# A change to a kernel

A Trainium2 kernel in raw Bass. Each change is traced through the code before it is run; then its result is given, and at the end why.

## The inputs

From the reference program:

~~~python
kernel_name = 'mk_conv_seq_d2_conv_nchw512_101b3e'
~~~

The reference program's inputs, by name, type and shape:

~~~text
x: float32 [8, 512, 32, 32]
L0_conv_gn_w: float32 [512]
L0_conv_gn_b: float32 [512]
L0_conv_qkv_w: float32 [1536, 512]
L0_conv_qkv_b: float32 [1536]
L0_conv_proj_w: float32 [512, 512]
L0_conv_proj_b: float32 [512]
L1_conv_wq: float32 [512, 512]
L1_conv_wk: float32 [512, 512]
L1_conv_wv: float32 [512, 512]
L1_conv_wo: float32 [512, 512]
L1_conv_ln_w: float32 [512]
L1_conv_ln_b: float32 [512]
~~~

## The kernel

This version passes the check below. Parts that the changes do not touch are left out, as marked.

~~~python
from contextlib import ExitStack
from dataclasses import dataclass
import numpy as np
import concourse.bass as bass
from concourse import mybir
ALU = mybir.AluOpType
ACT = mybir.ActivationFunctionType
F32 = mybir.dt.float32
F32R = mybir.dt.float32r
AX_X = mybir.AxisListType.X
P = 128
HALF = 512
BATCH, C, N = 8, 512, 1024
CT = C // P
NT = N // P
HEADS, HD = 8, 64
PAIRS = HEADS // 2
GROUP = C // 32
GN_EPS = 1e-5
ATT_SCALE = HD ** -0.5
class Count:
    def __init__(self, keys, step=1):
        self.value = {k: (n + 1) * step for n, k in enumerate(keys)}
        assert len(self.value) == len(keys)
    def __call__(self, key):
        return self.value[key]
ALL_HEADS, ALL_PAIRS = BATCH * HEADS, BATCH * PAIRS
STEPS = NT
TILES = ALL_HEADS * STEPS
# ... lines 30 to 50 stand in the diff
        if kind == 0 and g > 0:
            o = [("o", b0 - 1, t, i) for t in range(CT) for i in range(2)]
            for s in range(7):
                put(b, 1 + s, o[s])
            put(a + 2, 0, o[7])
# ... lines 56 to 74 stand in the diff
    return "vqko".index(piece[0]) * PAIRS + piece[-1] % PAIRS
PIECES = list(dict.fromkeys(piece_of(u) for u in UNIT_ORDER if u[0] in "vkqo" and u[0] != "vt"))
W_SLOTS = 2
FRESH = [m for m, piece in enumerate(PIECES) if piece_index(piece) not in map(piece_index, PIECES[:m])]
EARLY = 5
V_ORDER = [u for u in UNIT_ORDER if u[0] == "v"]
V_BEFORE = {u: w[1:] for w, u in zip(V_ORDER, V_ORDER[1:])}
def last_unit(piece):
    return (*piece, 1)
AHEAD = 3
def max_tile(h, s):
    if s < AHEAD:
        return h, NT - AHEAD + s
    return (h + 1, s - AHEAD) if h + 1 < ALL_HEADS else None
def before(h, s):
    return (h, s - 1) if s else (h - 1, STEPS - 1)
BANKS = 3
READ_BEHIND = dict(m=12, k=18, q=18, v=12, vt=18, o=14, g=10)
FREE_STEPS = {(h, s) for h in range(ALL_HEADS) for s in range(STEPS) if max_tile(h, s) and (h, s) not in PARTS}
POOL_PAIR = (1, 2)
def bank_events():
    at, begin, end = 0, {}, {}
    def take(e, columns):
        nonlocal at
        begin.setdefault(e, at)
        at += columns
        end[e] = at
    for u in PROLOGUE:
        take(u, 12)
    for h in range(ALL_HEADS):
        for s in range(STEPS):
            at += 6
            if (h, s) in FREE_STEPS:
                take(("m", *max_tile(h, s)), 2)
            else:
                at += 2
            for u, parts in PARTS.get((h, s), []):
                take(u, {"g": 1, "vt": 2}.get(u[0], 12 * len(parts) // len(UNIT_PARTS)))
            at += 4
    for u in EPILOGUE:
        take(u, 12)
    return begin, end
def assign_banks():
    begin, end = bank_events()
    lives = [[] for _ in range(BANKS)]
    for e in begin:
        if e[0] == "m":
            for i in POOL_PAIR:
                lives[i].append(e)
    def read(e):
        return end[e] + READ_BEHIND[e[0]]
    def clash(e, w):
        if begin[e] < end[w] and begin[w] < end[e]:
            return 1000
        return max(0, min(read(e), read(w)) - max(begin[e], begin[w]))
    bank, had = {}, {}
    for e in begin:
        if e[0] != "m":
            near = [[w for w in lives[i] if abs(begin[w] - begin[e]) < 100] for i in range(BANKS)]
            i = min(range(BANKS), key=lambda i: (sum(clash(e, w) for w in near[i]), i not in POOL_PAIR,
                                                 max([read(w) for w in near[i] if begin[w] < begin[e]], default=0)))
            bank[e] = i
            lives[i].append(e)
    for e in begin:
        where = POOL_PAIR if e[0] == "m" else (bank[e],)
        had[e] = [max((w for w in lives[i] if begin[w] < begin[e]), key=begin.get, default=None) for i in where]
    return bank, had
BANK, HAD_BANK = assign_banks()
def q_slot(h):
    return h % 3
def k_slot(h):
    return h % 4
@dataclass
class FirstLayer:
    ctx: ExitStack
    programs: dict
    shared: dict
    signals: dict
FIRST = []
def attention_layer(nc, x, w_pieces, bias_half, bias_v, bias_o, gn_wb, x1, consts):
    ident, gmat, s_const = consts
    ctx, places = ExitStack(), ExitStack()
    def sb(name, shape, dt=F32):
        return places.enter_context(nc.sbuf_tensor(name, shape, dt))
    def sem(name):
        return ctx.enter_context(nc.semaphore(name))
    wh = sb("w_high", [P, W_SLOTS, CT * P], F32R)
    wl = sb("w_low", [P, W_SLOTS, CT * P], F32R)
    xs = sb("x_tiles", [P, CT, N])
    hh = sb("h_high", [P, CT, N], F32R)
    hl = sb("h_low", [P, CT, N], F32R)
    k1 = sb("k_high_low", [P, 4, N], F32R)
    k2 = sb("k_high_one", [P, 4, N], F32R)
    q1 = sb("q_high_high", [P, 3, N], F32R)
    q2 = sb("q_low_max", [P, 3, N], F32R)
    v1 = sb("v_high", [P, 2, NT, 3, HD], F32R)
    v2 = sb("v_low", [P, 2, NT, 3, HD], F32R)
    ph = sb("p_high", [P, 2, N], F32R)
    pl = sb("p_low", [P, 2, N], F32R)
    p_full = sb("p_full", [P, 2, N])
    nd = sb("num_den", [P, 2, N])
    on = sb("o_normed", [P, N])
    oh = sb("o_high", [P, PAIRS, N], F32R)
    ol = sb("o_low", [P, PAIRS, N], F32R)
    v32 = sb("v_full", [P, HALF])
    sb("spare_small", [P, 2, 2, NT])
    mtop = sb("row_max_top", [P, 2, NT], F32R)
    bh = sb("bias_qk", [HD, 3 * HEADS])
    par = sb("columns", [P, 4, CT])
    bv, bo, gn_w, gn_b = (par[:, i, :] for i in range(4))
    bst = sb("bn_parts", [P, 2, 6])
    mv = sb("mean_var", [P, CT, 2])
    carry = sb("carry", [P, 1])
    gs = sb("gn_small", [P, 9, CT])
    dcol = sb("den_columns", [P, 2, NT])
    rcol = sb("rec_columns", [P, 2, NT])
    rrow = nc.dram_tensor("rec_rows", [2, N], F32).ap()
    w_split = nc.dram_tensor("w_split", [4 * PAIRS, 2, P, CT * P], F32).ap()
    tiles = ctx.enter_context(nc.psum_tensor("tiles", [P, 4, N], F32))
    ring, pv = tiles[:, 0:2, :], tiles[:, 2, HALF:N]
    banks = [tiles[:, 2, 0:HALF], tiles[:, 3, 0:HALF], tiles[:, 3, HALF:N]]
    raw2 = xs[:, :, :].rearrange("p c n -> p (c n)").rearrange("p (w m o) -> p w m o", w=2, m=CT)
    wv_p, wo_p = (t[:, :, :].rearrange("p c n -> p (c n)").rearrange("p (a m o) -> p a m o", a=2, m=CT)
                  for t in (hh, hl))
    s_unit, s_sc, s_max, s_phu, s_plu = (sem(n) for n in ("s_unit", "s_sc", "s_max", "s_phu", "s_plu"))
    s_ph, s_p32, s_kqh, s_v32, s_vh, s_nd, s_oh, s_hh, s_rawh = (
        sem(n) for n in ("s_ph", "s_p32", "s_kqh", "s_v32", "s_vh", "s_nd", "s_oh", "s_hh", "s_rawh"))
    s_mrow = [sem(f"s_mrow{i}") for i in range(2)]
# ... lines 203 to 209 stand in the diff
    s_raw2, s_raw2h, s_raw2l = sem("s_prod_raw"), sem("s_prod_high"), sem("s_prod_low")
    s_w = [sem(f"s_w{i}") for i in range(W_SLOTS)]
    s_twin = {(kind, i): sem(f"s_twin_{kind}{i}") for kind in "kq" for i in range(2)}
    s_dcol, s_rrow, s_rb = ([sem(f"{n}{a}") for a in range(2)] for n in ("s_dcol", "s_rrow", "s_rb"))
    s_xin = [sem(f"s_xin{i}") for i in range(CT)]
    s_xout = [sem(f"s_xout{i}") for i in range(CT)]
    s_par = sem("s_par")
    unit = Count(UNIT_ORDER)
    kq = Count([u for u in UNIT_ORDER if u[0] in ("k", "q")])
    vv = Count([u for u in UNIT_ORDER if u[0] == "v"])
    vt = Count([u for u in UNIT_ORDER if u[0] == "vt"])
    oo = Count([u for u in UNIT_ORDER if u[0] == "o"])
    bn2 = Count([(b, t, i) for b in range(BATCH) for t in range(CT) for i in range(2)])
    bt = Count([(b, t) for b in range(BATCH) for t in range(CT)])
    gst = Count([(b, w) for b in range(BATCH) for w in ("dev", "mean", "sq", "esum", "var", "ws", "bs")])
    in_turn = []
    for b in range(BATCH):
        in_turn += ([("r", b - 2)] if b > 1 else []) + [("x", b)]
    xin = Count(in_turn + [("r", BATCH - 2), ("r", BATCH - 1)], 16)
    xout = Count(list(range(BATCH)), 16)
    def fill_of(u):
        return banks[BANK[u]]
    def maxima(h, i):
        return h * NT + i + 1
    def max_place(h, s):
        return tiles[:, 3, :] if (h, s) in FREE_STEPS else ring[:, (h * STEPS + s + 1) % 2, :]
    h32 = Count([(0, 0)] + [(b, t) for b in range(1, BATCH) for t in range(CT)])
    def place(w):
        if w < W_SLOTS:
            return on[:, w * HALF:(w + 1) * HALF], wh[:, w, :], wl[:, w, :]
        if w < EARLY:
            a, cols = (w - W_SLOTS) // 2, slice((w % 2) * HALF, (w % 2 + 1) * HALF)
            return nd[:, a, cols], ph[:, a, cols], pl[:, a, cols]
        i = (w - EARLY) % 2
        return (xs[:, 2 * i, 0:HALF], xs[:, 2 * i, HALF:N].bitcast(F32R), xs[:, 2 * i + 1, 0:HALF].bitcast(F32R))
    def place_use(w):
        return (w, 1) if w < EARLY else (EARLY + (w - EARLY) % 2, (w - EARLY) // 2 + 1)
    def tensor(pe, then):
        mm = nc.tensor.matmul
        def fill_free(u):
            for w in HAD_BANK[u]:
                if w is not None:
                    bank_read(w)
        def bank_read(w):
            if w[0] == "m":
                pe.wait_ge(s_mx, maxima(*w[1:]))
            elif w[0] == "g":
                pe.wait_ge(s_gst, gst((w[1], "mean" if w[2] == 0 else "var")))
            elif w[0] == "v":
                pe.wait_ge(s_v32, vv(w))
            elif w[0] == "vt":
                pe.wait_ge(s_vl, vt(w))
            elif w[0] == "o":
                pe.wait_ge(s_x1, oo(w))
# ... lines 264 to 269 stand in the diff
            slot = m % W_SLOTS
            high, low = (oh, ol) if u[0] == "o" else (hh, hl)
            if 0 in parts:
                if m < W_SLOTS:
                    pe.wait_ge(s_rawh, m + 1)
                    pe.wait_ge(s_rawl, m + 1)
                else:
                    pe.wait_ge(s_w[slot], 32 * (m // W_SLOTS))
                if u[0] == "o":
                    pe.wait_ge(s_ol, PAIRS * (u[1] + 1))
# ... lines 280 to 286 stand in the diff
                w1, w2 = wh[:, slot, c * P:(c + 1) * P], wl[:, slot, c * P:(c + 1) * P]
# ... lines 288 to 294 stand in the diff
            fill_free(u)
            pe.wait_ge(s_v32, vv(("v", u[1], u[2])))
            for j in range(NT // 2):
                last = nc.tensor.transpose(fill[:, j * P:(j + 1) * P], v32[:, j * P:(j + 1) * P], ident[:, :])
            last.then_inc(s_unit, 1)
        def group_sums(u):
            fill = fill_of(u)
            fill_free(u)
            if u[2] == 0:
                pe.wait_ge(s_mv, bt((u[1], CT - 1)))
                src = mv[:, :, 0]
            else:
                pe.wait_ge(s_gst, gst((u[1], "esum")))
                src = gs[:, 3, :]
            mm(fill[:, 0:CT], gmat[:, :], src, start=True, stop=True).then_inc(s_unit, 1)
        def unit_work(u, parts=UNIT_PARTS):
            if u[0] == "g":
                group_sums(u)
            elif u[0] == "vt":
                turn_v(u)
            else:
                project(u, parts)
        def max_products(h, i, out):
            first = (i // 4) * HALF + i % 4
            for n in range(2):
                last = mm(out[:, n * HALF:(n + 1) * HALF], q1[:, q_slot(h), first:first + HALF - 3:4],
                          k1[:, k_slot(h), n * HALF:(n + 1) * HALF], start=True, stop=True)
            last.then_inc(s_max, 1)
        def take_first_max(i):
            if i % 4 == 0:
                pe.wait_ge(s_kqh, kq(("q", 0, i // 4)))
                pe.wait_ge(s_twin["q", i // 4], 32)
                pe.wait_ge(s_kql, kq(("k", 0, 1)))
            if i > 1:
                pe.wait_ge(s_mx, i - 1)
            max_products(0, i, ring[:, i % 2, :])
        def take_max(h, i, at):
            g = h // 2
            if h % 2 == 0 and i == 0:
                pe.wait_ge(s_kql, kq(("k", g, 1)))
            if h % 2 == 0 and i % 4 == 0:
                pe.wait_ge(s_kqh, kq(("q", g, i // 4)))
                pe.wait_ge(s_twin["q", i // 4], 32 * (g + 1))
            t = at[0] * STEPS + at[1]
            if at in FREE_STEPS:
                fill_free(("m", h, i))
            elif t > 0:
# ... lines 342 to 344 left out
            max_products(h, i, max_place(*at))
        def scores(h, s):
            t, wk, wq = h * STEPS + s, k_slot(h), q_slot(h)
# ... lines 348 to 361 left out
            for n in range(2):
                mm(out[:, n * HALF:(n + 1) * HALF], k1[:, wk, keys[n]], q1[:, wq, queries], start=True, stop=False)
            if s % 4 == 0:
                pe.wait_ge(s_mrow[s // 4], 16 * (h + 1))
            for n in range(2):
                last = mm(out[:, n * HALF:(n + 1) * HALF], k2[0:HD + 1, wk, keys[n]], q2[0:HD + 1, wq, queries],
                          start=False, stop=True)
            last.then_inc(s_sc, 1)
        def weights_of(v, t, n):
            h, j = t // STEPS, 2 * (t % 4) + n
            return v[:, (h // 2) % 2, j, h % 2:h % 2 + 2, :].rearrange("p a d -> p (a d)")
        def weigh_high(t):
            if t % 4 == 0 and t > 0:
                pe.wait_ge(s_nd, t // 4)
            if t % (2 * STEPS) == 0:
                pe.wait_ge(s_vl, vt(("vt", t // (2 * STEPS), 1)))
            pe.wait_ge(s_ph, t + 1)
            for n in range(2):
                p = ph[:, t % 2, n * HALF:(n + 1) * HALF]
                mm(pv[:, :], weights_of(v1, t, n), p, start=(t % 4 == 0 and n == 0), stop=False)
                last = mm(pv[:, :], weights_of(v2, t, n), p, start=False, stop=False)
            last.then_inc(s_phu, 1)
        def weigh_low(t):
            pe.wait_ge(s_pl, t + 1)
            for n in range(2):
                last = mm(pv[:, :], weights_of(v1, t, n), pl[:, t % 2, n * HALF:(n + 1) * HALF],
                          start=False, stop=(t % 4 == 3 and n == 1))
            last.then_inc(s_plu, 1)
        def step(h, s):
            t = h * STEPS + s
# ... lines 392 to 397 left out
            for u, parts in PARTS.get((h, s), []):
                unit_work(u, parts)
# ... lines 400 to 410 left out
        for h in range(ALL_HEADS):
            for s in range(STEPS):
                step(h, s)
# ... lines 414 to 416 left out
        def last_output(t, out):
# ... lines 418 to 420 left out
            pe.wait_ge(s_ol, ALL_PAIRS)
            pe.wait_ge(s_oh, ALL_PAIRS)
            for i in range(2):
                cols = slice(i * HALF, (i + 1) * HALF)
                for c in range(CT):
# ... lines 426 to 428 left out
                    last = mm(out[:, cols], w2, oh[:, c, cols], start=False, stop=(c == CT - 1))
                last.then_inc(s_unit, 1)
        then(pe, last_output)
    def scalar(act, then):
# ... lines 433 to 441 left out
            act.wait_ge(s_sc, t + 1)
            if t > 1:
                act.wait_ge(s_phu, t - 1)
            nc.scalar.activation(ph[:, r, :], ring[:, r, :], ACT.Exp, scale=ATT_SCALE).then_inc(s_ph, 1)
            if t > 1:
                act.wait_ge(s_pl, t - 1)
            nc.scalar.activation(p_full[:, r, :], ring[:, r, :], ACT.Exp, scale=ATT_SCALE).then_inc(s_p32, 1)
        def product_high(n):
            to, m = (wv_p, wo_p)[n // CT], n % CT
            if n == 0:
                act.wait_ge(s_unit, unit(last_unit(("v", ALL_PAIRS - 1))))
            act.wait_ge(s_raw2, 16 * (n // CT + 1))
            nc.scalar.activation(to[:, 0, m, :], raw2[:, n // CT, m, :], ACT.Copy).then_inc(s_raw2h, 1)
        def numer_denom(t):
            h, i = t // STEPS, (t % STEPS) // 4
            act.wait_ge(s_plu, t + 1)
            if i == 0 and h > 1:
                act.wait_ge(s_on, h - 1)
            nc.scalar.activation(nd[:, h % 2, i * HALF:(i + 1) * HALF], pv[:, :], ACT.Copy).then_inc(s_nd, 1)
        def kq_high(u):
            kind, n, i = u
            fill = fill_of(u)
            act.wait_ge(s_unit, unit(u))
            cols = slice(i * HALF, (i + 1) * HALF)
            for a in range(2):
                h = 2 * n + a
                if kind == "q" and h > 2:
                    act.wait_ge(s_sc, (h - 3) * STEPS + 4 * (i + 1))
                bias = (HEADS if kind == "k" else 0) + h % HEADS
                to = q1[0:HD, q_slot(h), cols] if kind == "q" else k1[0:HD, k_slot(h), cols]
                last = nc.scalar.activation(to, fill[a * HD:(a + 1) * HD, :], ACT.Identity,
                                            bias=bh[:, bias:bias + 1])
            last.then_inc(s_kqh, 1)
        def v_full(u):
            p = u[1] % PAIRS
            act.wait_ge(s_unit, unit(u))
            if vv(u) > 1:
                act.wait_ge(s_unit, unit(("vt", *V_BEFORE[u])))
            nc.scalar.activation(v32[:, :], fill_of(u)[:, :], ACT.Identity, bias=bv[:, p:p + 1]).then_inc(s_v32, 1)
        def v_high(u):
            n, i = u[1], u[2]
            act.wait_ge(s_unit, unit(u))
            nc.scalar.activation(v1[:, n % 2, 4 * i:4 * i + 4, 0:3:2, :],
                                 fill_of(u)[:, :].rearrange("p (j a d) -> p j a d", j=4, a=2),
                                 ACT.Copy).then_inc(s_vh, 1)
        def normed_full(b, t):
            act.wait_ge(s_gab, b + 1)
# ... lines 489 to 495 stand in the diff
            else:
                act.wait_ge(s_h32, h32((b, t)))
            nc.scalar.activation(hh[:, t, :], xs[:, t, :], ACT.Copy).then_inc(s_hh, 1)
        def o_high(g):
            act.wait_ge(s_on, 2 * g + 2)
            nc.scalar.activation(oh[:, g % PAIRS, :], on[:, :], ACT.Copy).then_inc(s_oh, 1)
        def unit_high(u):
            if u[0] in ("k", "q"):
                kq_high(u)
            elif u[0] == "v":
                v_full(u)
            elif u[0] == "vt":
                v_high(u)
        def step(h, s):
            t = h * STEPS + s
# ... lines 511 to 525 stand in the diff
                split_high(t + EARLY)
            if h == ALL_HEADS - 2:
                product_high(s)
        for w in range(EARLY):
            split_high(w)
        act.wait_ge(s_par, 16 * 4)
        normed_full(0, 0)
        for t in range(CT):
            normed_high(0, t)
        for u in PROLOGUE:
            unit_high(u)
        for w in range(W_SLOTS, EARLY):
            act.wait_ge(s_split[w], 32)
        for h in range(ALL_HEADS):
            for s in range(STEPS):
                step(h, s)
        numer_denom(TILES - 1)
        then(act, lambda: o_high(ALL_PAIRS - 1))
    def vector(dve, then):
        stt, tt = nc.vector.scalar_tensor_tensor, nc.vector.tensor_tensor
        def split_low(w):
            raw, high, low = place(w)
            dve.wait_ge(s_rawh, w + 1)
            tt(low, raw, high.bitcast(F32), ALU.subtract).then_inc(s_rawl, 1)
        def reduce_first_max(i):
            dve.wait_ge(s_max, i + 1)
            nc.vector.reduce_max(mtop[:, 0, i:i + 1], ring[:, i % 2, :], AX_X).then_inc(s_mx, 1)
        def normed_first(t):
            nc.vector.tensor_scalar(xs[:, t, :], xs[:, t, :], gs[:, 6, t:t + 1], gs[:, 7, t:t + 1], ALU.mult,
                                    ALU.add).then_inc(s_f32, 1)
        def reduce_max(h, i, at):
            dve.wait_ge(s_max, maxima(h, i))
            if h > 1:
                dve.wait_ge(s_mrow[i // 4], 16 * (h - 1))
            nc.vector.reduce_max(mtop[:, h % 2, i:i + 1], max_place(*at), AX_X).then_inc(s_mx, 1)
        def p_low(t):
            r = t % 2
            dve.wait_ge(s_p32, t + 1)
            if t > 1:
                dve.wait_ge(s_plu, t - 1)
            tt(pl[:, r, :], p_full[:, r, :], ph[:, r, :].bitcast(F32), ALU.subtract).then_inc(s_pl, 1)
        def kq_low(u):
            kind, n, i = u
            fill = fill_of(u)
            dve.wait_ge(s_kqh, kq(u))
            cols = slice(i * HALF, (i + 1) * HALF)
            for a in range(2):
                h = 2 * n + a
                bias = (HEADS if kind == "k" else 0) + h % HEADS
                w = q_slot(h) if kind == "q" else k_slot(h)
                to = q2[0:HD] if kind == "q" else k1[HD:P]
                high = q1[0:HD] if kind == "q" else k1[0:HD]
                last = stt(out=to[:, w, cols], in0=fill[a * HD:(a + 1) * HD, :],
                           scalar=bh[:, bias:bias + 1], in1=high[:, w, cols].bitcast(F32),
                           op0=ALU.add, op1=ALU.subtract)
            last.then_inc(s_kql, 1)
        def v_low(u):
            n, i = u[1], u[2]
            dve.wait_ge(s_vh, vt(u))
            js = slice(4 * i, 4 * i + 4)
            tt(v2[:, n % 2, js, 0:3:2, :], fill_of(u)[:, :].rearrange("p (j a d) -> p j a d", j=4, a=2),
               v1[:, n % 2, js, 0:3:2, :].bitcast(F32), ALU.subtract).then_inc(s_vl, 1)
# ... lines 588 to 615 left out
            dve.wait_ge(s_unit, unit(("g", b, 1)))
            nc.vector.tensor_scalar(gs[:, 4, :], fill[:, 0:CT], GN_EPS, None, ALU.add).then_inc(s_gst, 1)
        def group_scale(b):
            dve.wait_ge(s_rstd, b + 1)
            tt(gs[:, 6, :], gs[:, 5, :], gn_w, ALU.mult).then_inc(s_gst, 1)
            dve.wait_ge(s_gst, gst((b, "ws")))
            tt(gs[:, 2, :], gs[:, 8, :], gs[:, 6, :], ALU.mult).then_inc(s_gst, 1)
            dve.wait_ge(s_gst, gst((b, "bs")))
            tt(gs[:, 7, :], gn_b, gs[:, 2, :], ALU.subtract).then_inc(s_gab, 1)
        def unit_low(u):
            if u[0] in ("k", "q"):
                kq_low(u)
            elif u[0] == "vt":
                v_low(u)
            elif u[0] == "o":
                residual(u)
            elif u[0] == "g" and u[2] == 0:
                group_deviation(u[1])
            elif u[0] == "g":
                variance_out(u[1])
        def tile_stats(b, t):
            dve.wait_ge(s_xin[t], xin(("x", b)))
            if t > 0:
                dve.wait_ge(s_mv, bt((b, t - 1)))
            for i in range(2):
                nc.vector.bn_stats(bst[:, i, :], xs[:, t, i * HALF:(i + 1) * HALF]).then_inc(s_bn, 1)
            dve.wait_ge(s_bn, bn2((b, t, 1)))
            nc.vector.memset(carry[:, :], 0.0)
            nc.vector.bn_aggr(mv[:, t, :], bst[:, :, :].rearrange("p a s -> p (a s)")).then_inc(s_mv, 1)
        def normed_low(b, t):
            dve.wait_ge(s_hh, bt((b, t)))
            tt(hl[:, t, :], xs[:, t, :], hh[:, t, :].bitcast(F32), ALU.subtract).then_inc(s_hl, 1)
        def o_low(g):
            dve.wait_ge(s_on, 2 * g + 2)
            dve.wait_ge(s_oh, g + 1)
            tt(ol[:, g % PAIRS, :], on[:, :], oh[:, g % PAIRS, :].bitcast(F32), ALU.subtract).then_inc(s_ol, 1)
        def reciprocal(h):
            a = h % 2
            dve.wait_ge(s_dcol[a], 16 * (h // 2 + 1))
            nc.vector.reciprocal(rcol[:, a, :], dcol[:, a, :]).then_inc(s_rec, 1)
        def step(h, s):
            t = h * STEPS + s
            b = h // HEADS + 1
            block = max_tile(h, s)
            if t > 0:
                p_low(t - 1)
                for u in UNITS.get(before(h, s), []):
                    unit_low(u)
# ... lines 664 to 678 stand in the diff
            if t > 0 and t - 1 + EARLY < len(FRESH):
                split_low(t - 1 + EARLY)
            if t - 1 >= (ALL_HEADS - 2) * STEPS and t - 1 < (ALL_HEADS - 1) * STEPS:
                product_low((t - 1) % STEPS)
        nc.vector.memset(gs[:, 0, :], -0.5).then_inc(s_dset, 1)
        for t in range(CT):
            tile_stats(0, t)
        group_deviation(0)
        for w in range(W_SLOTS):
            split_low(w)
        variance_out(0)
        for w in range(W_SLOTS, EARLY):
            split_low(w)
        dve.wait_ge(s_par, 16 * 4)
        group_scale(0)
        dve.wait_ge(s_gab, 1)
        for t in range(1, CT):
            normed_first(t)
        for t in range(CT):
            normed_low(0, t)
        for u in PROLOGUE[2:6]:
            unit_low(u)
        for i in range(5):
            reduce_first_max(i)
        for u in PROLOGUE[6:]:
            unit_low(u)
        for w in range(W_SLOTS, EARLY):
            dve.wait_ge(s_split[w], 32)
        for h in range(ALL_HEADS):
            for s in range(STEPS):
                step(h, s)
        p_low(TILES - 1)
        reciprocal(ALL_HEADS - 1)
        then(dve, lambda: o_low(ALL_PAIRS - 1), last_residual)
    def gpsimd(pool, then):
        def normalise(h):
            a = h % 2
            rows = slice(a * HD, (a + 1) * HD)
# ... lines 717 to 728 stand in the diff
        nc.gpsimd.memset(v2[:, :, :, 1, :].bitcast(F32), 0.0).then_inc(s_pset, 1)
        pool.wait_ge(s_pset, 2)
        nc.gpsimd.memset(k2[HD:HD + 1, :, :].bitcast(F32), -1.0).then_inc(s_pset, 1)
        pool.wait_ge(s_pset, 3)
        pool.wait_ge(s_dset, 1)
# ... lines 734 to 740 stand in the diff
        then(pool)
    def sync(sp, early, then, raw4):
        def load_raw(w):
            i, use = place_use(w)
            if w >= EARLY:
                sp.wait_ge(s_hl, bt((0, CT - 1)))
            if use > 1:
                sp.wait_ge(s_rawl, w - 1)
            sp.dma_start(place(w)[0], w_pieces[piece_index(PIECES[FRESH[w]])]).then_inc(s_raw[i], 16)
        def store_split(w):
            _, high, low = place(w)
            to = w_split[piece_index(PIECES[FRESH[w]])]
            sp.wait_ge(s_rawl, w + 1)
            sp.dma_start(to[0], high.bitcast(F32)).then_inc(s_split[place_use(w)[0]], 16)
            sp.dma_start(to[1], low.bitcast(F32)).then_inc(s_split[place_use(w)[0]], 16)
        def load_piece(m):
            slot = m % W_SLOTS
            sp.wait_ge(s_unit, unit(last_unit(PIECES[m - W_SLOTS])))
            if m < 2 * W_SLOTS:
                sp.wait_ge(s_split[m - W_SLOTS], 32)
            if m in FRESH:
                i, use = place_use(FRESH.index(m))
                sp.wait_ge(s_split[i], 32 * use)
            src = w_split[piece_index(PIECES[m])]
            sp.dma_start(wh[:, slot, :].bitcast(F32), src[0]).then_inc(s_w[slot], 16)
            sp.dma_start(wl[:, slot, :].bitcast(F32), src[1]).then_inc(s_w[slot], 16)
        def twins(u):
            kind, n, i = u
            cols = slice(i * HALF, (i + 1) * HALF)
            sp.wait_ge(s_kqh, kq(u))
            for a in range(2):
                w = (q_slot if kind == "q" else k_slot)(2 * n + a)
                to, high = (q1[HD:P], q1[0:HD]) if kind == "q" else (k2[0:HD], k1[0:HD])
                sp.dma_start(to[:, w, cols].bitcast(F32), high[:, w, cols].bitcast(F32)).then_inc(s_twin[kind, i], 16)
        def max_to_row(h, i):
            sp.wait_ge(s_mx, maxima(h, 4 * i + 3))
            row = q2[HD:HD + 1, q_slot(h), i * HALF:(i + 1) * HALF].bitcast(F32)
            sp.dma_start(row.rearrange("o (p k) -> o p k", p=P), mtop[:, h % 2, 4 * i:4 * i + 4].bitcast(F32)
                         ).then_inc(s_mrow[i], 16)
        def den_to_columns(h):
            a = h % 2
            row = (1 - a) * HD
            sp.wait_ge(s_nd, 2 * h + 2)
            sp.dma_start(dcol[:, a, :], nd[row:row + 1, a, :].rearrange("o (p k) -> o p k", p=P)
                         ).then_inc(s_dcol[a], 16)
        def rec_to_row(h):
            a = h % 2
# ... lines 788 to 791 left out
        def rec_to_rows(h):
            a = h % 2
            sp.wait_ge(s_rrow[a], 16 * (h // 2 + 1))
            if h > 1:
                sp.wait_ge(s_ol, h // 2)
# ... lines 797 to 804 left out
        def load_residual(b, t):
            if b + 1 < BATCH:
                sp.wait_ge(s_hl, bt((b + 1, t)))
# ... lines 808 to 816 left out
        def step(h, s):
            here = UNITS.get((h, s), [])
            block = max_tile(h, s)
            t = h * STEPS + s
# ... lines 821 to 848 left out
            if h >= HEADS and h % HEADS == 2 and s == 2:
                store(h // HEADS - 1, CT - 1)
            if h >= HEADS and h % HEADS == 2 and s == 3:
                after_store(h // HEADS - 1, CT - 1)
# ... lines 853 to 859 left out
            if h % HEADS == 6 and s == 2 and h // HEADS + 1 < BATCH:
                for t in range(CT):
                    load_residual(h // HEADS, t)
# ... lines 863 to 880 left out
        for h in range(ALL_HEADS):
            for s in range(STEPS):
                step(h, s)
# ... lines 884 to 889 left out
    FIRST.append(FirstLayer(
        ctx, dict(tensor=tensor, scalar=scalar, vector=vector, gpsimd=gpsimd, sync=sync),
        dict(tiles=tiles, wv_p=wv_p, wo_p=wo_p),
        dict(s_sc=s_sc, s_p32=s_p32, s_pl=s_pl, s_plu=s_plu, s_mx=s_mx, s_nd=s_nd, s_kql=s_kql, s_vl=s_vl, s_ol=s_ol,
             s_oh=s_oh, s_on=s_on, s_x1=s_x1, s_unit=s_unit, s_mrow=s_mrow, s_raw2l=s_raw2l, s_raw2h=s_raw2h,
             stored=tokens_before, residual_done=lambda t: oo(("o", BATCH - 1, t, 1)),
             units_read=(kq(("q", ALL_PAIRS - 1, 1)), vt(("vt", ALL_PAIRS - 1, 1))),
             turned=unit(("vt", ALL_PAIRS - 1, 1)))))
# ... lines 898 to 910 left out
def round_order(i):
    t, a, b, c = batches_of(i)
    before = batch(i - 2)
# ... lines 914 to 919 left out
    elif i == 0:
        order = [("qt", b), ("kt", b), ("rows", t), ("xs", a), ("s", b), ("q", a), ("at", b), ("u", b)]
    elif i == 1:
        order = [("k", b), ("t", 0, t), ("qt", b), ("kt", b), ("t", 1, t), ("t", 2, t), ("t", 3, t),
                 ("x", 0, c), ("x", 1, c), ("id", a), ("x", 2, c), ("x", 3, c), ("s", b), ("rows", t), ("xs", a), ("e", 0, c),
                 ("e", 1, c), ("at", b), ("e", 2, c), ("u", b)]
    elif t is not None:
        order = [("q", b), ("t", 0, t), ("t", 1, t), ("id", a), ("k", b), ("t", 2, t), ("t", 3, t), ("e", 3, before),
                 ("qt", b), ("kt", b), ("x", 0, c), ("x", 1, c), ("rows", t), ("x", 2, c), ("x", 3, c), ("xs", a),
                 ("s", b), ("e", 0, c), ("e", 1, c), ("at", b), ("e", 2, c), ("u", b)]
    else:
        order = [("q", b), ("id", a), ("k", b), ("e", 3, before), ("qt", b), ("kt", b), ("x", 0, c), ("x", 1, c),
                 ("x", 2, c), ("x", 3, c), ("xs", a), ("s", b), ("e", 0, c), ("at", b), ("e", 1, c), ("u", b),
                 ("e", 2, c)]
    if i == BATCH:
        order.append(("e", 3, c))
    return [u for u in order if u[-1] is not None]
SPLIT1 = ("qt", "kt", "at", "xs")
UNITS1 = [u for i in ROUNDS for u in round_order(i)]
SLOTS1 = 4
TIME1 = dict(q=(5.4, 6), k=(5.4, 6), w=(5.4, 2.5), o=(5.4, 2), e=(5.4, 2.5), s=(2.9, 2), u=(2.6, 1.3), t=(0.9, 2.7), x=(0.9, 4),
             rows=(0.9, 32), id=(0.9, 6), qt=(0.9, 2.5), kt=(0.9, 2.5), xs=(0.9, 2.5), at=(0.4, 1.5))
HELD1 = {("rows", 0): 11, ("rows", 1): 19, ("o", 0, 0): 9, ("o", 1, 0): 4, ("o", 3, 0): 4, ("id", 1): 4}
def tile_slots():
    until, holder, slot, last, at, copied = [1, 2, 3, 0], [None] * SLOTS1, {}, {}, 0, 0
    for u in UNITS1:
        i = until.index(min(until))
        slot[u], last[u] = i, holder[i]
        at += TIME1[u[0]][0]
        free = at + HELD1.get(u, TIME1[u[0]][1])
        if u[0] == "t":
            copied = free = max(copied, at) + TIME1["t"][1]
        until[i], holder[i] = free, u
    return slot, last
SLOT1, HOLDER1 = tile_slots()
def top_layer(nc, x1, y, raw4, ln_wb, shapes_only, ident):
    first = FIRST.pop()
    mem, told = first.shared, first.signals
    with first.ctx as ctx:
        def sb(name, shape, dt=F32):
            return ctx.enter_context(nc.sbuf_tensor(name, shape, dt))
        def sem(name):
            return ctx.enter_context(nc.semaphore(name))
        def flat(ap):
            return ap.rearrange("p a b -> p (a b)")
        def whole(ap):
            return ap.rearrange("p a b c -> p (a b c)")
# ... lines 967 to 970 left out
        for i in range(2):
            x1_tiles.append(sb(f"x1_full{i}", [P, 2, N]))
            ww.append(sb(f"w_part{i}", [P, CT, C], F32R))
# ... lines 974 to 977 left out
        for i in range(2):
            back.append(sb(f"x_back{i}", [P, NT // 2, C]))
            xrow.append(sb(f"x_rows_part{i}", [P, RT, C], F32R))
        q_t, k_t = (sb(n, [P, 2, CT, TOP], F32R) for n in ("q_turned_parts", "k_turned_parts"))
        a_t = whole(q_t[:, :, :, :])[:, 0:2 * RT * TOP].rearrange("p (a j r) -> p a j r", a=2, j=RT)
# ... lines 983 to 985 left out
        raw_row = whole(qkn[:, :, :, :])
# ... lines 987 to 999 left out
        wq_row, wk_row = whole(wq[:, :, :, :]), whole(wk[:, :, :, :])
# ... lines 1001 to 1003 left out
        s_unit, s_load_w = sem("s_unit1"), sem("s_load_w")
        a_tok, a_sq, a_hi, a_ex, a_xh, a_row, a_z = (
            sem(n) for n in ("a_tok", "a_sq", "a_hi", "a_ex", "a_xh", "a_row", "a_z"))
        d_imp, d_cnt, d_sel, d_id, d_lo, d_ln, d_sm, d_set, d_row, d_y = (
            sem(n) for n in ("d_imp", "d_cnt", "d_sel", "d_id", "d_lo", "d_ln", "d_sm", "d_set", "d_row", "d_y"))
        p_pow, d_xl = sem("p_pow"), sem("d_xl")
        a_w, d_w, s_wr, a_wqk, p_wqk, s_lnb = (
            sem(n) for n in ("a_w", "d_w", "s_wr", "a_wqk", "p_wqk", "s_lnb"))
        s_gath = [sem(f"s_gath{r}") for r in range(RT)]
        s_scat = [sem(f"s_scat{r}") for r in range(RT)]
        s_tokd = [sem(f"s_tokd{i}") for i in range(2)]
        s_back = [sem(f"s_back{i}") for i in range(2)]
        s_in = [sem(f"s_x1in{c}") for c in range(CT)]
        s_again = [sem(f"s_again{i}") for i in range(2)]
        s_out = [sem(f"s_yout{i}") for i in range(2)]
# ... lines 1019 to 1023 left out
        ids = Count([(k, b) for b in ALL for k in (0, 1, "whole")])
        ln = Count([(w, k, b) for b in ALL for w in "qk"
                    for k in ("s0", "a0", "s1", "a1", "eps", "w0", "b0", "w1", "b1")])
# ... lines 1027 to 1030 left out
        def second_tensor(pe, last_output):
# ... lines 1032 to 1164 left out
            def change(u):
# ... lines 1166 to 1168 left out
                pe.wait_ge(d_lo, lo(("at", u[1])))
# ... lines 1170 to 1175 left out
            for i in ROUNDS:
                for u in round_order(i):
# ... lines 1178 to 1212 left out
                    elif kind == "at":
# ... lines 1214 to 1216 left out
        def second_scalar(act, last_o_high):
            act_ = nc.scalar.activation
            high_of = dict(xs=flat(xsp[:, 0, :, :]), qt=flat(q_t[:, 0, :, :]), kt=flat(k_t[:, 0, :, :]),
                           at=flat(a_t[:, 0, :, :]))
# ... lines 1221 to 1290 left out
        def second_vector(dve, last_o_low, last_residual):
            v = nc.vector
            part_of = dict(xs=[flat(xsp[:, i, :, :]) for i in range(2)],
                           qt=[flat(q_t[:, i, :, :]) for i in range(2)], kt=[flat(k_t[:, i, :, :]) for i in range(2)],
                           at=[flat(a_t[:, i, :, :]) for i in range(2)])
# ... lines 1296 to 1380 left out
            def softmax_in(b):
                src = slot(("s", b)).rearrange("p (r c) -> p r c", r=RT)[:, :, 0:TOP]
                step = lambda k: dve.wait_ge(d_sm, sf((k, b)))
                dve.wait_ge(s_unit, unit(("s", b)))
                v.tensor_scalar(ex[:, :, :], src, TOP_SCALE, None, ALU.mult).then_inc(d_sm, 1)
                step("scale")
                v.tensor_scalar(fin[:, :, :], ex[:, :, :], 0.0, 0.0, ALU.mult, ALU.is_equal).then_inc(d_sm, 1)
                v.memset(sc[:, :, :], 0.0).then_inc(d_sm, 1)
                step("zero")
                v.memset(carry[:, :], 0.0)
                v.copy_predicated(sc[:, :, :], fin[:, :, :], ex[:, :, :]).then_inc(d_sm, 1)
                step("guard")
                v.tensor_scalar(sc[:, :, :], sc[:, :, :], CLIP, -CLIP, ALU.min, ALU.max).then_inc(d_sm, 1)
                step("clip")
                v.reduce_max(sm[:, 3, :], sc[:, :, :], AX_X).then_inc(d_sm, 1)
                step("max")
                v.tensor_scalar(sm[:, 0, :], sm[:, 3, :], -1.0, None, ALU.mult).then_inc(d_sm, 1)
            def softmax_out(b):
                step = lambda k: dve.wait_ge(d_sm, sf((k, b)))
                dve.wait_ge(a_ex, RT * (b + 1))
                v.reciprocal(sm[:, 2, :], sm[:, 1, :]).then_inc(d_sm, 1)
                step("recip")
# ... lines 1403 to 1455 left out
            low(("at", 0))
# ... lines 1457 to 1479 left out
            low(("at", 1))
# ... lines 1481 to 1485 left out
            for i in ROUNDS[4:]:
# ... lines 1487 to 1516 left out
                if b is not None:
                    low(("at", b))
# ... lines 1519 to 1526 left out
        def second_gpsimd(pool):
# ... lines 1528 to 1530 left out
            def gather(b):
                pool.wait_ge(d_id, ids(("whole", b)))
# ... lines 1533 to 1537 left out
                else:
                    pool.wait_ge(told["s_oh"], ALL_PAIRS)
                    pool.wait_ge(told["s_ol"], ALL_PAIRS)
# ... lines 1541 to 1579 left out
        def load(sp, b):
            for c in range(CT):
                if b > 0:
                    sp.wait_ge(s_unit, unit(("t", CT - 1, b - 1)))
                else:
                    sp.wait_ge(told["s_sc"], (ALL_HEADS - 2) * STEPS)
# ... lines 1586 to 1592 left out
        def second_sync(sp, last_reciprocals, last_load, last_piece, last_store):
# ... lines 1594 to 1619 left out
            def load_weights(i):
                if i == 0:
                    sp.wait_ge(told["s_on"], ALL_HEADS)
# ... lines 1623 to 1695 left out
def make_constants(nc, ctx):
    ident = ctx.enter_context(nc.sbuf_tensor("identity", [P, P], F32))
# ... lines 1698 to 1721 left out
def kernel(**inputs):
    import concourse.bacc as bacc
    from concourse.bass_utils import run_bass_kernel_spmd
    a = {name: np.asarray(v) for name, v in inputs.items()}
# ... lines 1726 to 1728 left out
    arrays = dict(
# ... lines 1730 to 1732 left out
        bias_half=np.ascontiguousarray(qkv_b.reshape(3 * HEADS, HD).T),
# ... lines 1734 to 1743 left out
    ap = {name: nc.dram_tensor(f"in_{name}", v.shape, F32, kind="ExternalInput").ap() for name, v in arrays.items()}
# ... lines 1745 to 1751 left out
    r = run_bass_kernel_spmd(nc, [{f"in_{name}": v for name, v in arrays.items()}], core_ids=[0])
    return r.results[0]["out"].reshape(a["x"].shape)
~~~

## The check

Each version is built for the chip and then run in the instruction-level simulator with its race detector on. The run must end, and the outputs must be finite and agree with the reference within bounds. A version can fail by a data race, a semaphore race, a deadlock, NaN or inf, wrong values, a read of memory that it has not written, or a refusal by the build. The simulator fills memory that was never written with NaN and refuses most reads of bytes that still belong to an earlier tile.

## Change 1, to the kernel above

~~~diff
--- before.py
+++ after.py
@@ -30,21 +30,25 @@
 PROLOGUE = [("g", 0, 0), ("g", 0, 1), ("k", 0, 0), ("k", 0, 1), ("q", 0, 0), ("q", 0, 1), ("v", 0, 0), ("v", 0, 1),
             ("vt", 0, 0), ("vt", 0, 1)]
 EPILOGUE = [("o", BATCH - 1, t, i) for t in range(CT) for i in range(2)]
-UNIT_PARTS = (0, 1)
-def begins(k0, k1, q0, q1, v0, v1, vt0, vt1, whole=()):
-    begin = {("k", 0): k0, ("k", 1): k1, ("q", 0): q0, ("q", 1): q1, ("v", 0): v0, ("v", 1): v1}
-    return {**{u: (s, u in whole) for u, s in begin.items()}, ("vt", 0): vt0, ("vt", 1): vt1}
-PAIR_STEPS = (begins(0, 1, 6, 8, 2, 3, 3, 5, whole=(("k", 0), ("k", 1), ("v", 0), ("q", 1))),
-              begins(1, 3, 5, 8, 10, 12, 12, 14),
-              begins(0, 3, 6, 8, 10, 12, 12, 14),
-              begins(2, 4, 6, 8, 10, 12, 12, 14))
+UNIT_PARTS = tuple(range(CT))
+def whole(s):
+    return {s: UNIT_PARTS}
+def halves(s):
+    return {s: (0, 1), s + 1: (2, 3)}
+def by_tile(s):
+    return {s + c: (c,) for c in range(CT)}
+def begins(k0, k1, q0, q1, v0, v1, vt0, vt1):
+    return {("k", 0): k0, ("k", 1): k1, ("q", 0): q0, ("q", 1): q1, ("v", 0): v0, ("v", 1): v1,
+            ("vt", 0): {vt0: UNIT_PARTS}, ("vt", 1): {vt1: UNIT_PARTS}}
+PAIR_STEPS = (begins(whole(0), whole(1), halves(6), whole(8), whole(2), halves(3), 3, 5),
+              begins(halves(1), halves(3), halves(5), halves(8), halves(10), halves(12), 12, 14),
+              begins(halves(0), halves(2), halves(5), halves(7), by_tile(9), by_tile(9), 13, 15),
+              begins({-3: (0,), -2: (1,), -1: (2, 3)}, {-2: (0,), 0: (1, 2, 3)}, halves(4), halves(7),
+                     halves(10), halves(12), 12, 14))
 def parts_by_step():
     at = {}
     def put(h, s, u, parts=UNIT_PARTS):
         at.setdefault((h, s), []).append((u, parts))
-    def spread(h, s, u):
-        put(h, s, u, (0,))
-        put(h + (s + 1) // STEPS, (s + 1) % STEPS, u, (1,))
     for g in range(ALL_PAIRS):
         a, b, n, b0 = 2 * g, 2 * g + 1, g + 1, g // PAIRS
         kind = g % PAIRS
@@ -56,19 +60,21 @@
         if n == ALL_PAIRS:
             continue
         begin = PAIR_STEPS[kind]
-        for name, i in (("k", 0), ("k", 1), ("q", 0), ("q", 1), ("v", 0), ("v", 1)):
-            at_step, whole = begin[name, i]
-            (put if whole else spread)(a + at_step // STEPS, at_step % STEPS, (name, n, i))
-        for i in range(2):
-            at_step = begin["vt", i]
-            put(a + at_step // STEPS, at_step % STEPS, ("vt", n, i))
+        for (name, i), steps in begin.items():
+            for step, parts in steps.items():
+                put(a + step // STEPS, step % STEPS, (name, n, i), parts)
         if kind == 2 and b0 + 1 < BATCH:
             put(a, 0, ("g", b0 + 1, 0))
-            put(a, 3, ("g", b0 + 1, 1))
+            put(a, 2, ("g", b0 + 1, 1))
     return at
 PARTS = parts_by_step()
-UNITS = {at: [u for u, parts in us if 1 in parts] for at, us in PARTS.items()}
+UNITS = {at: [u for u, parts in us if UNIT_PARTS[-1] in parts] for at, us in PARTS.items()}
 UNIT_ORDER = PROLOGUE + [u for h in range(ALL_HEADS) for s in range(STEPS) for u in UNITS.get((h, s), [])] + EPILOGUE
+SPLIT_AT = {}
+for (h, s), us in UNITS.items():
+    for u in us:
+        late = u[0] == "v" and ("v", u[1], 1 - u[2]) in us and u[2] == 1
+        SPLIT_AT.setdefault((h, s + 1) if late else (h, s), []).append(u)
 def piece_of(u):
     return ("o", u[1], u[2]) if u[0] == "o" else (u[0], u[1])
 def piece_index(piece):
@@ -203,7 +209,7 @@
     s_pl, s_mx, s_kql, s_vl, s_x1, s_rec, s_bn, s_mv, s_gst, s_gab, s_h32, s_dset, s_rawl = (
         sem(n) for n in ("s_pl", "s_mx", "s_kql", "s_vl", "s_x1", "s_rec", "s_bn", "s_mv", "s_gst", "s_gab",
                          "s_h32", "s_dset", "s_rawl"))
-    s_on, s_ol, s_hl, s_rstd = (sem(n) for n in ("s_on", "s_ol", "s_hl", "s_rstd"))
+    s_on, s_ol, s_hl, s_hfree, s_rstd = (sem(n) for n in ("s_on", "s_ol", "s_hl", "s_hfree", "s_rstd"))
     s_raw = [sem(f"s_raw{i}") for i in range(EARLY + 2)]
     s_split = [sem(f"s_split{i}") for i in range(EARLY + 2)]
     s_pset, s_f32 = sem("s_pset"), sem("s_f32")
@@ -264,6 +270,7 @@
             else:
                 pe.wait_ge(s_kql, kq(w))
         def project(u, parts):
+            frees = u[0] == "v" and u[2] == 1 and u[1] % PAIRS == PAIRS - 1 and u[1] + 1 < ALL_PAIRS
             i = u[-1]
             fill = fill_of(u)
             m = PIECES.index(piece_of(u))
@@ -280,7 +287,7 @@
                     pe.wait_ge(s_oh, PAIRS * (u[1] + 1))
                 fill_free(u)
             cols = slice(i * HALF, (i + 1) * HALF)
-            for c in [2 * part + j for part in parts for j in range(2)]:
+            for c in parts:
                 if u[0] == "k" and u[1] % PAIRS == 0 and i == 0:
                     pe.wait_ge(s_hl, bt((u[1] // PAIRS, c)))
                     pe.wait_ge(s_hh, bt((u[1] // PAIRS, c)))
@@ -288,7 +295,9 @@
                 mm(fill[:, :], w1, high[:, c, cols], start=(c == 0), stop=False)
                 mm(fill[:, :], w1, low[:, c, cols], start=False, stop=False)
                 last = mm(fill[:, :], w2, high[:, c, cols], start=False, stop=(c == CT - 1))
-            if 1 in parts:
+                if frees and c < CT - 1:
+                    last.then_inc(s_hfree, 1)
+            if UNIT_PARTS[-1] in parts:
                 last.then_inc(s_unit, 1)
         def turn_v(u):
             fill = fill_of(u)
@@ -489,7 +498,9 @@
             a, c = gs[:, 6, t:t + 1], gs[:, 7, t:t + 1]
             nc.scalar.activation(xs[:, t, :], xs[:, t, :], ACT.Identity, bias=c, scale=a).then_inc(s_h32, 1)
         def normed_high(b, t):
-            if b > 0 and t >= 1:
+            if b > 0 and t < CT - 1:
+                act.wait_ge(s_hfree, (CT - 1) * (b - 1) + t + 1)
+            elif b > 0:
                 act.wait_ge(s_unit, unit(("v", PAIRS * b - 1, 1)))
             if b == 0 and t > 0:
                 act.wait_ge(s_f32, t)
@@ -511,15 +522,15 @@
             if t % 4 == 1 and t > 1:
                 numer_denom(t - 2)
             exps(t)
-            for u in UNITS.get((h, s), []):
+            for u in SPLIT_AT.get((h, s), []):
                 unit_high(u)
             b = h // HEADS + 1
-            if h % HEADS == 5 and b < BATCH and 1 <= s <= 4:
-                normed_full(b, s - 1)
-            if h % HEADS == 5 and b < BATCH and s >= 5:
-                normed_high(b, s - 5)
-            if h % HEADS == 6 and b < BATCH and s == 0:
-                normed_high(b, CT - 1)
+            if h % HEADS == 4 and b < BATCH and s >= 6:
+                normed_full(b, s - 6)
+            if h % HEADS == 5 and b < BATCH and s < 2:
+                normed_full(b, s + 2)
+            if h % HEADS == 5 and b < BATCH and 2 <= s < 6:
+                normed_high(b, s - 2)
             if h % 2 == 0 and h > 0 and s == 7:
                 o_high(h // 2 - 1)
             if t + EARLY < len(FRESH):
@@ -664,15 +675,13 @@
             if b < BATCH:
                 if h % HEADS == 3 and s in (1, 3, 4, 5):
                     tile_stats(b, (1, 3, 4, 5).index(s))
-                if h % HEADS == 5 and s >= 6:
-                    normed_low(b, s - 6)
-                if h % HEADS == 6 and s < 2:
-                    normed_low(b, s + 2)
+                if h % HEADS == 5 and 3 <= s < 7:
+                    normed_low(b, s - 3)
             if h % 2 == 1 and h > 1 and s == 0:
                 o_low(h // 2 - 1)
             if block:
                 reduce_max(*block, (h, s))
-            if b < BATCH and h % HEADS == 5 and s == 0:
+            if b < BATCH and h % HEADS == 4 and s == 5:
                 group_scale(b)
             if h > 0 and s == 3:
                 reciprocal(h - 1)
@@ -717,12 +726,12 @@
             pool.wait_ge(s_rb[a], 16 * (h // 2 + 1))
             pool.wait_ge(s_nd, 2 * h + 2)
             if a == 1:
-                pool.wait_ge(s_rstd, min((h + 3) // HEADS + 1, BATCH))
+                pool.wait_ge(s_rstd, min((h + 5) // HEADS + 1, BATCH))
             nc.gpsimd.tensor_tensor(on[rows, :], nd[rows, a, :], on[rows, :], ALU.mult).then_inc(s_on, 1)
         def rstd(b):
             pool.wait_ge(s_gst, gst((b, "var")))
             if b > 0:
-                pool.wait_ge(s_on, HEADS * (b - 1) + 4)
+                pool.wait_ge(s_on, HEADS * (b - 1) + 3)
             nc.gpsimd.tensor_tensor(gs[:, 5, :], gs[:, 4, :], gs[:, 0, :], ALU.pow).then_inc(s_rstd, 1)
         nc.gpsimd.memset(v1[:, :, :, 1, :].bitcast(F32), 1.0).then_inc(s_pset, 1)
         pool.wait_ge(s_pset, 1)
@@ -734,7 +743,7 @@
         rstd(0)
         for h in range(1, ALL_HEADS):
             b = h // HEADS + 1
-            if h % HEADS == 5 and b < BATCH:
+            if h % HEADS == 4 and b < BATCH:
                 rstd(b)
             normalise(h - 1)
         normalise(ALL_HEADS - 1)
~~~

### Trace

1. Hunks in order.
 - `PAIR_STEPS`, `UNIT_PARTS`: units are cut into four channel tiles. Kind 2 runs `v` tile by tile and moves `k`/`q`. Kind 3 starts the next batch's `k` at steps -3, -2, -1 and 0.
 - `parts_by_step`: generic puts, `g` 1 moved to step 2. `SPLIT_AT` delays ACT's handling of the second `v`.
 - New semaphore `s_hfree`, incremented in `project` for c = 0..2.
 - `normed_high` waits on `s_hfree`.
 - ACT, DVE and Pool steps of `normed_full`, `normed_high`, `normed_low`, `group_scale` and `rstd` move earlier, with new counts on `s_rstd` and `s_on`.

2. Does `s_hfree` count correctly? For n = 3, kind 2 has a = 4, so steps 9..12 are (5,1)..(5,4). Each step runs v0 tile c, then v1 tile c. v1 gives hfree 1, 2, 3 at (5,1), (5,2), (5,3), and `s_unit` at (5,4). `normed_high(1,t)` waits t+1, and t = 3 waits for unit (v,3,1). q(3,1) ended at (5,0). The Trainium skill says matmuls start and complete in program order, so all readers of `hh[:, c]` and `hl[:, c]` are past. For b = 7 the base is 18, from n = 3..23. The n = 31 units are excluded. This closes.

3. Does the next k see its data? k(4,0) takes c0 at (5,5), c1 at (5,6), and c2, c3 at (5,7), waiting on `s_hl` and `s_hh` per c. ACT writes at (5,2..5), DVE at (5,3..6). k(4,1) takes c0 at (5,6), after k0's c0 wait, and the rest at (6,0). All of these are covered.

4. Norm chain. `g` 1 is issued at (4,2), `variance_out` at DVE (4,3), Pool `rstd` in h = 4, `group_scale` at DVE (4,5), `normed_full` from ACT (4,6). Pool has finished normalise(2) by then, so `s_on` = 8(b-1)+3 matches. For normalise(3), (3+5)//8+1 = 2, and rstd(0), rstd(1) are issued. At h = 63 the min gives 8. No cycle appears.

5. Can `SPLIT_AT` deadlock? Step (5,4) holds v0 and v1; v1 goes to (5,5), before vt0, since key (5,4) was inserted first. `v_full(v1)` waits for vt(3,0), so vt0 must not sit in v1's bank. By hand with (4,7) starting at 0: q0 gets bank 1, q1 (8..32) bank 2, v0 (44..101) bank 1, v1 (47..104) bank 0. vt0 begins at 116. The reads are 113 in bank 1 and 50 in bank 2, with zero clash, so it takes bank 2. k(4,0) takes bank 1 and waits for v0. k(4,1) takes bank 0 and waits for v1 at (5,6), which ACT reads at (5,5) after vt0. vt1 takes bank 2 behind vt0. No cycle results.

6. Weight slots. k4's slot follows q3, ended at (5,0); q4's follows v3, ended at (5,4). The last unit of each piece is i = 1 in each order. This holds.

7. k slots. `k_slot(9)` = 1 is head 5's slot. k(4,0) writes columns 0..511 at ACT (5,7). `weights_of` gives key tiles 2*(t%4)+n, so head 5 last needs half 0 at s = 5. k(4,1) writes half 1 after PE (6,0), past scores (5,7). Head 5's maxima ended at (5,2). q(4,0) for head 9 has its `s_sc` wait. The memory is safe.

8. Is the semaphore of the k twins still single-valued at its wait? `twins` waits only on `s_kqh`, then adds 16 twice to `s_twin["k", i]`. The reader in `scores` is left out. `take_max` waits only for the q twins, so pair 3's k twins must be awaited at 32*4 = 128 by head 6's scores.

9. Where do scores (6,0) stand? The non-free maximum of step t goes to `ring[(t+1)%2]`, the place of scores t+1, so scores (6,0) must follow the maximum of (5,7). `bank_events` counts 6 columns (four score matmuls plus two of `weigh_low`), then 2, then the units, then 4 (`weigh_high`). ACT's `numer_denom(t - 2)` agrees. So scores (6,0) come after the units of (5,7).

10. k(4,0) now completes in the units of (5,7). ACT then gives `s_kqh`, and SP may issue its twins, raising the same `s_twin["k", 0]` towards 160, before PE reaches the wait for 128. Formerly k(4,0) completed at (6,3), after that wait. The Trainium skill warns on the DMA page that with two DMAs in flight on one semaphore the later one's increments can fill the count. None of SP's own printed waits is on `s_twin`.

11. Do other kinds have this? Kind 0 completes k0 at (a,0), after scores (a,0). k(4,1) completes at (6,0), likewise after. For q, pair 3's waits stand at (5,3) and (5,7), with q(4) at (6,5) and (7,0). Only k(4,0), and its repeats per batch, falls before its wait. The exact wait line is left out, so an earlier wait cannot be excluded.

12. Weighing: the banks, `s_hfree` and norm counts close. The fault left is `s_twin["k", 0]`, whose wait for pair 3 can be met by pair 4's increments. The forecast is a semaphore race, with doubt from the unseen lines of `scores`.

Verdict before the run: it fails with a semaphore race (chance of passing: 42 in 100).

### Result

The version deadlocked.

~~~text
DeadlockException: Deadlock detected!
simulate(): machine quiescent with 8 timeline(s) still parked — deadlock:
  Core 0: ACT waits for PE, PE waits for ACT.
  Core 0: ACT is stuck at I-20320 (Activation, kernel.py:489): s_unit (Sem101) is 326 and must be >= 327. PE I-13167 (Matmult, kernel.py:307) would add 1, but comes 4 instructions after I-13163, where PE is stuck; 9 more instructions would add to it.
  Core 0: PE is stuck at I-13163 (EventSemaphore, just before kernel.py:307): s_v32 (Sem109) is 63 and must be >= 64. ACT I-20320 (Activation, kernel.py:489) would add 1, but ACT is stuck at it.
  Core 0: PL is stuck at I-26757 (EventSemaphore, just before kernel.py:730): s_rb1 (Sem165) is 480 and must be >= 496. SP I-28765 (DMACopy, kernel.py:806) would add 16, but comes 16 instructions after I-28740, where SP is stuck; 1 more instruction would add to it.
  Core 0: DVE is stuck at I-25185 (TensorTensor, kernel.py:597): s_vh (Sem110) is 62 and must be >= 63. ACT I-20322 (Activation, kernel.py:493) would add 1, but comes 1 instruction after I-20320, where ACT is stuck; 1 more instruction would add to it.
  Core 0: SP is stuck at I-28740 (DMACopy, kernel.py:787): s_mx (Sem118) is 499 and must be >= 500. DVE I-25188 (TensorReduce, kernel.py:571) would add 1, but comes 2 instructions after I-25185, where DVE is stuck; 12 more instructions would add to it.
~~~

## Trying a fix

ACT stands in `v_full` of ("v", 31, 1), awaiting `s_unit` 327, unit ("vt", 31, 0). PE stands before that unit at `s_v32` >= 64; its own input needs 63, so 64 comes from `fill_free`. Step 5's sums omit that pair 31 has no following `k` pieces, so (61,6) becomes free. On step 5's scale, vt0 spans 116..118, read 136; the maximum spans 128..130, read 142: 8 in banks 1 and 2. v1, moved by `by_tile(9)`, ends at 104, read 116: 0 in bank 0, which vt0 takes. SP, Pool and DVE queue behind. A repair can keep a `vt` out of the bank of the `v` whose ACT read waits for it. The rule belongs in `clash`, covering every pair; a moved step would cure one case.

~~~diff
--- before.py
+++ after.py
@@ -131,5 +131,5 @@
         return end[e] + READ_BEHIND[e[0]]
     def clash(e, w):
-        if begin[e] < end[w] and begin[w] < end[e]:
+        if (begin[e] < end[w] and begin[w] < end[e]) or (e[0] == "vt" and V_BEFORE.get(w) == e[1:]):
             return 1000
         return max(0, min(read(e), read(w)) - max(begin[e], begin[w]))
~~~

Pair 31's vt0 moves to bank 2, last held by q1, whose DVE read is past. The maximum at (61,6) then waits for `s_vl`, which needs only ACT and DVE work already released; vt1 stays in bank 0. A `vt` placed elsewhere keeps its bank, since only the forbidden bank costs more. The remaining risk is left-out code after head 61. Chance of passing: 70 in 100.

The patched version passed the check.

The run bears out the allocation rule; it does not settle step 10's doubt on a chip, where the patched version was not run. The patch cures the fault: the forbidden order leaves `assign_banks`, while the tile-by-tile schedule stays. It adds one order, as the maximum at (61,6) now waits for vt0's DVE read. Nothing in the result tests the wider `V_BEFORE` pairs alone.

## Why change 1 failed

The deciding rule comes from the code: `clash` scores time only, while `v32` is a single buffer that needs vt0 transposed before v1's copy. A bank that makes vt0 wait for v1's copy closes a cycle, and nothing in the cost ruled that bank out as such. Before the change kind 2 avoided it by chance: v1 used steps 12 and 13 with vt0 at 12, so the intervals overlapped and `clash` returned 1000. A chip would hang too, since the waits are the kernel's own.

The trace in hindsight. Step 5 named the exact hazard, "vt0 must not sit in v1's bank", but closed it from one hand run for n = 3. There k(4,0) and k(4,1) still have parts at (5,5) and (5,6), so (5,6) is not free. For n = 31, `if n == ALL_PAIRS: continue` leaves the next pair out, and the choice turns. "No cycle results" was unchecked for the last trip, and step 12's claim that the banks close repeats that error.

Steps 10 to 12 forecast a race on `s_twin["k", 0]`. The failing run reported none, and the patched version keeps that same schedule and passes. The claimed race is therefore not a fault under the check.

To carry over. When a change reorders units whose PSUM bank is chosen by a timing cost, check that no bank chosen makes a unit wait for work that itself waits for that unit. Either the cost forbids such a bank outright, or the assignment must be worked for every kind of trip, the last one included, where absent units free steps for other bank users.
